# A change to a kernel

A Trainium2 kernel in Tile for eight cores. Each change is traced through the code before it is run; then its result is given, and at the end why.

## The inputs

From the reference program:

~~~python
kernel_name = 'mk_flamingo_gated_d1_seqx_r4_88210a'
~~~

The reference program's inputs, by name, type and shape, before any split over the cores:

~~~text
x: bfloat16 [4, 512, 512]
ctx_1024: bfloat16 [4, 512, 256]
g_xattn: bfloat16 [1]
g_ffn: bfloat16 [1]
L0_xattn_in_proj_w: bfloat16 [512, 256]
L0_xattn_conv_w: bfloat16 [512, 4]
L0_xattn_conv_b: bfloat16 [512]
L0_xattn_x_proj_w: bfloat16 [48, 512]
L0_xattn_dt_proj_w: bfloat16 [512, 16]
L0_xattn_dt_proj_b: bfloat16 [512]
L0_xattn_A_log: bfloat16 [512, 16]
L0_xattn_D: bfloat16 [512]
L0_ffn_gate_w: bfloat16 [8, 512]
L0_ffn_wd: bfloat16 [8, 128, 512]
L0_ffn_bd: bfloat16 [8, 128]
L0_ffn_wu: bfloat16 [8, 512, 128]
L0_ffn_bu: bfloat16 [8, 512]
L0_ffn_ws_d: bfloat16 [128, 512]
L0_ffn_bs_d: bfloat16 [128]
L0_ffn_ws_u: bfloat16 [512, 128]
L0_ffn_bs_u: bfloat16 [512]
~~~

## The kernel

This version passes the check below.

~~~python
import concourse.bass as bass
from concourse import mybir
from concourse.masks import make_identity
from concourse.libnrt import (
    PhysicalAddress,
    get_dma_mask_from_physical,
    logical_to_physical_core_id,
    TRN2_NUM_CORES_PER_NODE as NODE,
)
from concourse.kernels.custom_comms.operand import DstId, remote_transfer
AF = mybir.ActivationFunctionType
ALU = mybir.AluOpType
f32 = mybir.dt.float32
bf = mybir.dt.bfloat16
POOL = mybir.EngineType.Pool
P = 128
L = 512
NS = 16
TC = 256
NCH = L // TC
NB = TC // P
GRP = 4
def input_shard_spec():
    return {
        "x": (("core_a", "core_b"), None, None),
        "ctx_1024": (("core_a", "core_b"), None, None),
        "L0_xattn_dt_proj_w": ("hbm", None),
        "L0_xattn_dt_proj_b": ("hbm",),
        "L0_xattn_A_log": ("hbm", None),
        "L0_xattn_D": ("hbm",),
    }
def _engines(src, dst, want, taken=0):
    free = get_dma_mask_from_physical(src, dst) & ~taken
    es = [e for e in range(16) if free >> e & 1][:want]
    assert len(es) == want
    return sum(1 << e for e in es)
def kernel(tc, ins, outs):
    nc = tc.nc
    out = outs[0]
    x, ctx = ins["x"], ins["ctx_1024"]
    V, S, G, T = nc.vector, nc.scalar, nc.gpsimd, nc.tensor
    groups = [list(range(8))]
    pid = nc.sync.partition_id()
    par = pid % 2
    own = par * 256
    oth = 256 - own
    pidall = pid
    pids = nc.scalar.partition_id()
    pars = pids % 2
    owns = pars * 256
    oths = 256 - owns
    from contextlib import ExitStack
    with ExitStack() as es:
        cst = es.enter_context(tc.sbuf_pool(name="cst", bufs=1))
        wk = es.enter_context(tc.sbuf_pool(name="wk", bufs=2))
        hp = es.enter_context(tc.sbuf_pool(name="hp", bufs=12))
        atp = es.enter_context(tc.sbuf_pool(name="atp", bufs=32))
        hcp = es.enter_context(tc.sbuf_pool(name="hcp", bufs=4))
        psB = es.enter_context(tc.psum_pool(name="psB", bufs=3))
        psY = es.enter_context(tc.psum_pool(name="psY", bufs=2))
        psF = es.enter_context(tc.psum_pool(name="psF", bufs=3))
        def ftile(shape, dtype=f32):
            return psF.tile(shape, dtype, name="f", tag="f")
        def btile(shape, dtype=f32):
            return psB.tile(shape, dtype, name="pb", tag="pb")
        wz = cst.tile([P, 512], bf, name="wz")
        V.memset(wz[:], 0.0)
        ident = cst.tile([P, P], bf, name="ident")
        make_identity(nc, ident[:])
        identf = cst.tile([P, P], f32, name="identf")
        G.tensor_copy(out=identf[:], in_=ident[:])
        mhalf = cst.tile([P, 1], f32, name="mhalf")
        G.memset(mhalf[:], -0.5)
        ebase = cst.tile([P, 2, NS], f32, name="ebase")
        G.memset(ebase[:], 2.718281828459045)
        onesf = cst.tile([P, P], f32, name="onesf")
        G.memset(onesf[:], 1.0)
        W = ins["L0_xattn_in_proj_w"]
        CW = ins["L0_xattn_conv_w"]
        CB = ins["L0_xattn_conv_b"]
        XP = ins["L0_xattn_x_proj_w"]
        ctxT = cst.tile([P, 2, L], bf, name="ctxT")
        nc.sync.dma_start_transpose(out=ctxT[:], in_=ctx[0])
        WTs = []
        for i, o in enumerate((own, oth)):
            w_ = cst.tile([P, 2, 256], bf, name=f"WT{i}")
            nc.sync.dma_start_transpose(out=w_[:], in_=W[bass.ds(o, 256), :])
            WTs.append(w_)
        xp = cst.tile([48, 2, 256], bf, name="xp")
        cws, cbs = [], []
        for i, o in enumerate((owns, oths)):
            cw = cst.tile([P, 2, 4], bf, name=f"cw{i}")
            nc.scalar.dma_start(out=cw[:], in_=CW[bass.ds(o, 256), :].rearrange("(a p) k -> p a k", p=P))
            cws.append(cw)
        dtw = cst.tile([P, 2, 16], bf, name="dtw")
        nc.scalar.dma_start(out=dtw[:], in_=ins["L0_xattn_dt_proj_w"][:].rearrange("(a p) r -> p a r", p=P))
        for i, o in enumerate((owns, oths)):
            nc.scalar.dma_start(out=xp[:, i, :], in_=XP[:, bass.ds(o, 256)])
        for i, o in enumerate((owns, oths)):
            cb = cst.tile([P, 2], bf, name=f"cb{i}")
            nc.scalar.dma_start(out=cb[:], in_=CB[bass.ds(o, 256)].rearrange("(a p) -> p a", p=P))
            cbs.append(cb)
        gts = cst.tile([P, 2], bf, name="gts")
        alog = cst.tile([P, 2, NS], bf, name="alog")
        nc.gpsimd.dma_start(out=alog[:], in_=ins["L0_xattn_A_log"][:].rearrange("(a p) n -> p a n", p=P))
        dtb = cst.tile([P, 2], bf, name="dtb")
        nc.gpsimd.dma_start(out=dtb[:], in_=ins["L0_xattn_dt_proj_b"][:].rearrange("(a p) -> p a", p=P))
        nc.gpsimd.dma_start(out=gts[:, 0:1], in_=ins["g_xattn"][:].unsqueeze(0).to_broadcast([P, 1]))
        nc.gpsimd.dma_start(out=gts[:, 1:2], in_=ins["g_ffn"][:].unsqueeze(0).to_broadcast([P, 1]))
        dsk = cst.tile([P, 2], bf, name="dsk")
        nc.gpsimd.dma_start(out=dsk[:], in_=ins["L0_xattn_D"][:].rearrange("(a p) -> p a", p=P))
        xz = cst.tile([P, 2, 512], bf, name="xz")
        nc.scalar.dma_start(out=xz[:], in_=x[0, bass.ds(owns, 256), :].rearrange("(a p) l -> p a l", p=P))
        wdT = cst.tile([P, 4, 1152], bf, name="wdT")
        wuT = cst.tile([P, 1, 4608], bf, name="wuT")
        nc.sync.dma_start_transpose(out=wdT[:, :, 0:1024], in_=ins["L0_ffn_wd"][:].rearrange("e b d -> (e b) d"))
        nc.sync.dma_start_transpose(out=wdT[:, :, 1024:1152], in_=ins["L0_ffn_ws_d"][:])
        warm = psY.tile([P, 512], f32, name="py")
        def warmup(k):
            for _ in range(k):
                T.matmul(warm[:], wz[:, 0:P], wz[:], start=True, stop=True)
        warmup(14)
        cdg = []
        for a in range(4):
            cd_ = cst.tile([P, 4, P], bf, name=f"cdg{a}")
            eng = V if a < 2 else G
            eng.tensor_tensor(
                out=cd_[:],
                in0=ident[:].unsqueeze(1).to_broadcast([P, 4, P]),
                in1=cws[a // 2][:, a % 2, :].unsqueeze(2).to_broadcast([P, 4, P]),
                op=ALU.mult,
            )
            cdg.append(cd_)
        cbf = cst.tile([P, 4], f32, name="cbf")
        for i in range(2):
            V.tensor_copy(out=cbf[:, 2 * i : 2 * i + 2], in_=cbs[i][:])
        dtbf = cst.tile([P, 2], f32, name="dtbf")
        G.tensor_copy(out=dtbf[:], in_=dtb[:])
        nA = cst.tile([P, 2, NS], f32, name="nA")
        G.tensor_tensor(out=nA[:], in0=ebase[:], in1=alog[:], op=ALU.pow)
        G.tensor_scalar(out=nA[:], in0=nA[:], scalar1=-1.0, scalar2=None, op0=ALU.mult)
        tg = cst.tile([P, 2], f32, name="tg")
        ddiag = cst.tile([P, 2, P], bf, name="ddiag")
        G.tensor_tensor(
            out=ddiag[:],
            in0=ident[:].unsqueeze(1).to_broadcast([P, 2, P]),
            in1=dsk[:].unsqueeze(2).to_broadcast([P, 2, P]),
            op=ALU.mult,
        )
        dtwT = cst.tile([16, 256], bf, name="dtwT")
        pw = ftile([16, 256], bf)
        for a in range(2):
            T.transpose(pw[:, a * P : (a + 1) * P], dtw[:, a, :], ident[:])
        V.tensor_copy(out=dtwT[:], in_=pw[:])
        xpT = cst.tile([P, 4, 48], bf, name="xpT")
        px = ftile([P, 4, 48], bf)
        for a in range(4):
            T.transpose(px[:, a, :], xp[:, a // 2, (a % 2) * P : (a % 2 + 1) * P], ident[0:48, 0:48])
        V.tensor_copy(out=xpT[:], in_=px[:])
        WdT = cst.tile([P, 4, 256], bf, name="WdT")
        for i in range(2):
            pv = ftile([P, 2, 256])
            for a in range(2):
                T.matmul(pv[:, a, :], xp[0:16, i, a * P : (a + 1) * P], dtwT[:], start=True, stop=True)
            S.copy(out=WdT[:, 2 * i : 2 * i + 2, :], in_=pv[:])
        def ln_stats(src, tagn):
            st = wk.tile([P, 6], f32, name="st", tag=tagn + "s")
            V.bn_stats(out=st[:], in_=src)
            mv = wk.tile([P, 2], f32, name="mv", tag=tagn + "m")
            V.bn_aggr(out=mv[:], in_=st[:])
            ve = wk.tile([P, 1], f32, name="ve", tag=tagn + "e")
            V.tensor_scalar(out=ve[:], in0=mv[:, 1:2], scalar1=1e-5, scalar2=None, op0=ALU.add)
            rs = wk.tile([P, 1], f32, name="rs", tag=tagn + "r")
            G.tensor_tensor(out=rs[:], in0=ve[:], in1=mhalf[:], op=ALU.pow)
            nb = wk.tile([P, 1], f32, name="nb", tag=tagn + "n")
            V.scalar_tensor_tensor(out=nb[:], in0=mv[:, 0:1], scalar=-1.0, in1=rs[:], op0=ALU.mult, op1=ALU.mult)
            return rs, nb, mv
        xs = []
        for a in range(4):
            xs_ = cst.tile([P, 4 + L], bf, name=f"xs{a}")
            G.memset(xs_[:, 0:4], 0.0)
            xs.append(xs_)
        u = [cst.tile([P, L], bf, name=f"u{a}") for a in range(4)]
        S.activation(out=tg[:], in_=gts[:], func=AF.Tanh)
        def in_proj(a):
            pp = ftile([P, L])
            for k in range(2):
                T.matmul(pp[:], WTs[a // 2][:, k, (a % 2) * P : (a % 2 + 1) * P], ctxT[:, k, :], start=(k == 0), stop=(k == 1))
            V.tensor_copy(out=xs[a][:, 4:], in_=pp[:])
        def conv(a):
            pc = ftile([P, L])
            for k in range(4):
                T.matmul(pc[:], cdg[a][:, k, :], xs[a][:, 1 + k : 1 + k + L], start=(k == 0), stop=(k == 3))
            S.activation(out=u[a][:], in_=pc[:], func=AF.Silu, bias=cbf[:, a : a + 1])
        pd = [btile([P, L]) for _ in range(2)]
        pC = btile([16, L])
        def proj(k):
            for a in range(2):
                T.matmul(pd[a][:], WdT[:, k, a * P : (a + 1) * P], u[k][:], start=(k == 0), stop=(k == 3))
            T.matmul(pC[:], xpT[:, k, 32:48], u[k][:], start=(k == 0), stop=(k == 3))
        in_proj(0)
        in_proj(1)
        conv(0)
        in_proj(2)
        conv(1)
        proj(0)
        in_proj(3)
        conv(2)
        proj(1)
        conv(3)
        proj(2)
        sz = cst.tile([P, 2, 512], bf, name="sz")
        for a in range(2):
            rs, nb, _ = ln_stats(xz[:, a, :], "z")
            S.activation(out=sz[:, a, :], in_=xz[:, a, :], func=AF.Silu, scale=rs[:, 0:1], bias=nb[:, 0:1])
        proj(3)
        delta = [cst.tile([P, L], f32, name=f"delta{a}") for a in range(2)]
        du = [cst.tile([P, L], bf, name=f"du{a}") for a in range(2)]
        duT = [cst.tile([P, L // P, P], bf, name=f"duT{a}") for a in range(2)]
        for a in range(2):
            S.activation(out=delta[a][:], in_=pd[a][:], func=AF.Softplus, bias=dtbf[:, a : a + 1])
        cs = cst.tile([16, L], bf, name="cs")
        V.tensor_copy(out=cs[:], in_=pC[:])
        cd = nc.dram_tensor("cd", [NS, L], bf, kind="Internal")
        nc.sync.dma_start(out=cd[:], in_=cs[:])
        Cb = [[cst.tile([P, GRP, TC], bf, name=f"Cb{c}{g}") for g in range(NS // GRP)] for c in range(NCH)]
        def cload(c, g):
            nc.sync.dma_start(
                out=Cb[c][g][:],
                in_=cd[g * GRP : (g + 1) * GRP, c * TC : (c + 1) * TC].unsqueeze(0).to_broadcast([P, GRP, TC]),
            )
        for g in range(NS // GRP):
            cload(0, g)
        bt = cst.tile([P, L // P, NS, 2], bf, name="bt")
        pB = ftile([P, L // P, NS])
        for tb in range(L // P):
            for k in range(4):
                T.matmul(pB[:, tb, :], u[k][:, tb * P : (tb + 1) * P], xpT[:, k, 16:32], start=(k == 0), stop=(k == 3))
        V.tensor_copy(out=bt[:], in_=pB[:].unsqueeze(3).to_broadcast([P, L // P, NS, 2]))
        dgB = [[cst.tile([P, GRP, P], bf, name=f"dgB{tb}{g}") for g in range(NS // GRP)] for tb in range(L // P)]
        def mk_dgB(tb, g):
            V.tensor_tensor(
                out=dgB[tb][g][:].rearrange("p n (q r) -> p n q r", r=2),
                in0=ident[:].rearrange("p (q r) -> p q r", r=2).unsqueeze(1).to_broadcast([P, GRP, 64, 2]),
                in1=bt[:, tb, g * GRP : (g + 1) * GRP].unsqueeze(2).to_broadcast([P, GRP, 64, 2]),
                op=ALU.mult,
            )
        for j in range(NB):
            mk_dgB(j, 0)
        for a in range(2):
            V.tensor_tensor(out=du[a][:], in0=delta[a][:], in1=u[a][:], op=ALU.mult)
            pq = ftile([P, L // P, P], bf)
            for tb in range(L // P):
                T.transpose(pq[:, tb, :], du[a][:, tb * P : (tb + 1) * P], ident[:])
            (V.tensor_copy if a == 0 else S.copy)(out=duT[a][:], in_=pq[:])
        nc.sync.dma_start_transpose(out=wuT[:, :, 0:4096], in_=ins["L0_ffn_wu"][:].rearrange("e d b -> (e d) b"))
        nc.sync.dma_start_transpose(out=wuT[:, :, 4096:4608], in_=ins["L0_ffn_ws_u"][:])
        for g in range(NS // GRP):
            cload(1, g)
        xr = cst.tile([P, NCH, 512], bf, name="xr")
        nc.sync.dma_start(
            out=xr[:],
            in_=x[0].rearrange("(c h t) d -> h t c d", c=NCH, h=2)[bass.ds(par, 1)].squeeze(0),
        )
        gw = cst.tile([8, 512], bf, name="gw")
        nc.gpsimd.dma_start(out=gw[:], in_=ins["L0_ffn_gate_w"][:])
        bd9 = cst.tile([9, P], bf, name="bd9")
        nc.gpsimd.dma_start(out=bd9[0:8, :], in_=ins["L0_ffn_bd"][:])
        nc.gpsimd.dma_start(out=bd9[8:9, :], in_=ins["L0_ffn_bs_d"][:].unsqueeze(0))
        bu9 = cst.tile([9, 512], bf, name="bu9")
        nc.gpsimd.dma_start(out=bu9[0:8, :], in_=ins["L0_ffn_bu"][:])
        nc.gpsimd.dma_start(out=bu9[8:9, :], in_=ins["L0_ffn_bs_u"][:].unsqueeze(0))
        sel = cst.tile([9, 9, P], bf, name="sel")
        G.tensor_copy(out=sel[:], in_=ident[0:9, 0:9].unsqueeze(2).to_broadcast([9, 9, P]))
        szT = cst.tile([P, 4, 256], bf, name="szT")
        gwT = cst.tile([P, 4, 8], f32, name="gwT")
        S8 = cst.tile([P, 8], f32, name="S8")
        def late_setup():
            for tb in range(4):
                pz = ftile([P, 256], bf)
                for a in range(2):
                    T.transpose(pz[:, a * P : (a + 1) * P], sz[:, a, tb * P : (tb + 1) * P], ident[:])
                S.activation(out=szT[:, tb, :], in_=pz[:], func=AF.Copy, scale=tg[:, 0:1])
            pg = ftile([P, 4, 8], bf)
            for k in range(4):
                T.transpose(pg[:, k, :], gw[:, k * P : (k + 1) * P], ident[0:8, 0:8])
            S.copy(out=gwT[:], in_=pg[:])
            ps8 = ftile([P, 8])
            for k in range(4):
                T.matmul(ps8[:], onesf[:], gwT[:, k, :], start=(k == 0), stop=(k == 3))
            S.copy(out=S8[:], in_=ps8[:])
        hprev = [[None] * (NS // GRP) for _ in range(2)]
        pys = {}
        def ssm_start(c):
            py = psY.tile([P, NB, 256], f32, name="py")
            pys[c] = py
            for a in range(2):
                for j in range(NB):
                    tb = c * NB + j
                    T.matmul(
                        py[:, j, a * P : (a + 1) * P],
                        u[a][:, tb * P : (tb + 1) * P],
                        ddiag[:, a, :],
                        start=(a == 0 and j == 0),
                        stop=False,
                    )
        def ssm(c, a, g):
            py = pys[c]
            ts = slice(c * TC, (c + 1) * TC)
            fin = a == 1 and g == NS // GRP - 1
            h = hp.tile([P, GRP, TC], bf, name="h")
            hc = hcp.tile([P, GRP, TC], bf, name="hc")
            def reduce(i0, n):
                for i in range(i0, i0 + n):
                    for j in range(NB):
                        T.matmul(
                            py[:, j, a * P : (a + 1) * P],
                            hc[:, i, j * P : (j + 1) * P],
                            ident[:],
                            start=False,
                            stop=(fin and i == GRP - 1 and j == NB - 1),
                        )
            for q in range(GRP // 2):
                n0 = 2 * q
                pb = btile([P, 2, TC])
                for j in range(NB):
                    tb = c * NB + j
                    T.matmul(
                        pb[:, :, j * P : (j + 1) * P],
                        duT[a][:, tb, :],
                        dgB[tb][g][:, n0 : n0 + 2, :],
                        start=True,
                        stop=True,
                    )
                for i in range(n0, n0 + 2):
                    n = g * GRP + i
                    at = atp.tile([P, TC], f32, name="at")
                    S.activation(out=at[:], in_=delta[a][:, ts], func=AF.Exp, scale=nA[:, a, n : n + 1])
                    init = 0.0 if c == 0 else hprev[a][g][:, i, TC - 1 : TC]
                    V.tensor_tensor_scan(
                        out=h[:, i, :],
                        data0=at[:],
                        data1=pb[:, i - n0, :],
                        initial=init,
                        op0=ALU.mult,
                        op1=ALU.add,
                    )
                    if fin:
                        V.tensor_tensor(out=hc[:, i, :], in0=h[:, i, :], in1=Cb[c][g][:, i, :], op=ALU.mult)
                        reduce(i, 1)
            if not fin:
                G.tensor_tensor(out=hc[:], in0=h[:], in1=Cb[c][g][:], op=ALU.mult)
                reduce(0, GRP)
            hprev[a][g] = h
        def gate_y(c):
            yg = wk.tile([P, NB, 256], bf, name="yg")
            V.tensor_tensor(out=yg[:], in0=pys[c][:], in1=szT[:, c * NB : (c + 1) * NB, :], op=ALU.mult)
            return yg
        def exchange(c, yg):
            rx, sem = rxs[c], cc.sems[c]
            if True:
                for arm in tc.SwitchCoreId([POOL], n=4 * NODE):
                    me = arm.logical % 8
                    first = arm.logical - me
                    base = me - me % 2
                    tr, taken = [], 0
                    for j in range(2):
                        ph = logical_to_physical_core_id(first + base + j, arm.node_id_4, trn_type="TRN2")
                        pa = PhysicalAddress.from_phys(ph)
                        m = _engines(arm.pa.phys, ph, 8, taken)
                        taken |= m
                        tr.append(
                            remote_transfer(
                                dst_ids=[DstId(rid=pa.rid, pnc=pa.pnc)],
                                dma_engine_mask=m,
                                remote_sem=sem.sem,
                                src=yg[:, j, :],
                                dst=rx[:, (me % 2) * 256 : (me % 2 + 1) * 256],
                            )
                        )
                    cc.remote_dma_fused(tr)
                cc.wait_inc(sem, 16, acquire=[rx[:]])
            return rx
        def ffn(c, rx, alloc, early):
            x2 = wk.tile([P, 512], f32, name="x2")
            V.tensor_tensor(out=x2[:], in0=xr[:, c, :], in1=rx[:], op=ALU.add)
            phs = {}
            def bias(grp):
                n = 4 if grp < 2 else 1
                ph = alloc([P, n, P])
                T.matmul(ph[:], bd9[:], sel[:, grp * 4 : grp * 4 + n, :], start=True, stop=False)
                phs[grp] = ph
            if early:
                for grp in range(3):
                    bias(grp)
            rs, nb, mv = ln_stats(x2[:], "f")
            xn = wk.tile([P, 512], bf, name="xn")
            S.activation(out=xn[:, 0:256], in_=x2[:, 0:256], func=AF.Identity, scale=rs[:, 0:1], bias=nb[:, 0:1])
            V.tensor_scalar(out=xn[:, 256:512], in0=x2[:, 256:512], scalar1=rs[:, 0:1], scalar2=nb[:, 0:1], op0=ALU.mult, op1=ALU.add)
            pf = ftile([P, 4, P])
            for k in range(4):
                T.transpose(pf[:, k, :], x2[:, k * P : (k + 1) * P], identf[:])
            x2T = wk.tile([P, 4, P], f32, name="x2T")
            S.copy(out=x2T[:], in_=pf[:])
            pT = ftile([P, 4, P], bf)
            for k in range(4):
                T.transpose(pT[:, k, :], xn[:, k * P : (k + 1) * P], ident[:])
            xnT = wk.tile([P, 4, P], bf, name="xnT")
            V.tensor_copy(out=xnT[:], in_=pT[:])
            def down(grp):
                if not early:
                    bias(grp)
                ph = phs[grp]
                for i, e in enumerate(range(grp * 4, min(grp * 4 + 4, 9))):
                    for k in range(4):
                        T.matmul(ph[:, i, :], wdT[:, k, e * P : (e + 1) * P], xnT[:, k, :], start=False, stop=(k == 3 and e in (3, 7, 8)))
            down(0)
            plg = ftile([P, 8])
            for k in range(4):
                T.matmul(plg[:], x2T[:, k, :], gwT[:, k, :], start=(k == 0), stop=(k == 3))
            down(1)
            nm = wk.tile([P, 1], f32, name="nm")
            V.tensor_scalar(out=nm[:], in0=mv[:, 0:1], scalar1=-1.0, scalar2=None, op0=ALU.mult)
            lg = wk.tile([P, 8], f32, name="lg")
            V.scalar_tensor_tensor(out=lg[:], in0=S8[:], scalar=nm[:, 0:1], in1=plg[:], op0=ALU.mult, op1=ALU.add)
            m8 = wk.tile([P, 8], f32, name="m8")
            V.max(out=m8[:], in_=lg[:])
            hb = wk.tile([P, 1], f32, name="hb")
            V.tensor_scalar(out=hb[:], in0=m8[:, 0:1], scalar1=m8[:, 1:2], scalar2=-0.5, op0=ALU.add, op1=ALU.mult)
            lc = wk.tile([P, 8], f32, name="lc")
            V.tensor_scalar(out=lc[:], in0=lg[:], scalar1=hb[:, 0:1], scalar2=rs[:, 0:1], op0=ALU.add, op1=ALU.mult)
            tnh = wk.tile([P, 8], f32, name="tnh")
            S.activation(out=tnh[:], in_=lc[:], func=AF.Tanh)
            V.tensor_scalar(out=tnh[:], in0=tnh[:], scalar1=1.0, scalar2=0.5, op0=ALU.add, op1=ALU.mult)
            cmb = wk.tile([P, 9], bf, name="cmb")
            G.memset(cmb[:, 8:9], 1.0)
            V.scalar_tensor_tensor(out=cmb[:, 0:8], in0=lg[:], scalar=m8[:, 1:2], in1=tnh[:], op0=ALU.is_ge, op1=ALU.mult)
            ges = []
            for grp in (0, 1):
                ge = wk.tile([P, 4, P], bf, name=f"ge{grp}")
                S.activation(out=ge[:], in_=phs[grp][:], func=AF.Gelu)
                ges.append(ge)
            down(2)
            pcT = ftile([9, P], bf)
            T.transpose(pcT[:], cmb[:], ident[:])
            cT = wk.tile([9, P], bf, name="cT")
            V.tensor_copy(out=cT[:], in_=pcT[:])
            hT = [wk.tile([P, 4 if grp < 2 else 1, P], bf, name=f"hT{grp}") for grp in range(3)]
            pbcs = []
            for grp in range(2):
                pbc = ftile([P, 4, P])
                for i in range(4):
                    T.matmul(pbc[:, i, :], sel[:, grp * 4 + i, :], cT[:], start=True, stop=True)
                pbcs.append(pbc)
            for grp in (0, 1):
                V.tensor_tensor(out=hT[grp][:], in0=ges[grp][:], in1=pbcs[grp][:], op=ALU.mult)
            S.activation(out=hT[2][:], in_=phs[2][:], func=AF.Gelu)
            po = ftile([P, 512])
            T.matmul(po[:], cT[:], bu9[:], start=True, stop=False)
            for e in (8, 0, 1, 2, 3, 4, 5, 6, 7):
                T.matmul(po[:], hT[e // 4][:, e % 4, :], wuT[:, 0, e * 512 : (e + 1) * 512], start=False, stop=(e == 7))
            fo = wk.tile([P, 512], bf, name="fo")
            V.scalar_tensor_tensor(out=fo[:], in0=po[:], scalar=tg[:, 1:2], in1=x2[:], op0=ALU.mult, op1=ALU.add)
            return fo
        def gather(c, fo):
            R, sem = Rs[c], cc.sems[NCH + c]
            if True:
                for arm in tc.SwitchCoreId([POOL], n=4 * NODE):
                    me = arm.logical % 8
                    first = arm.logical - me
                    ph = logical_to_physical_core_id(first, arm.node_id_4, trn_type="TRN2")
                    pa = PhysicalAddress.from_phys(ph)
                    cc.remote_dma_fused(
                        [
                            remote_transfer(
                                dst_ids=[DstId(rid=pa.rid, pnc=pa.pnc)],
                                dma_engine_mask=_engines(arm.pa.phys, ph, 8),
                                remote_sem=sem.sem,
                                src=fo[:],
                                dst=R[:, me, :],
                            )
                        ]
                    )
                    if me == 0:
                        cc.wait_inc(sem, 64, acquire=[R[:]])
            with tc.If(pidall == 0):
                ov = out.rearrange("b (c h t) d -> c h t b d", c=NCH, h=2)
                rv = R[:].rearrange("p (b h) d -> h p b d", h=2)
                for hh in range(2):
                    nc.sync.dma_start(out=ov[c, hh], in_=rv[hh])
        rxs = [cst.tile([P, 512], bf, name=f"rx{c}") for c in range(NCH)]
        Rs = [cst.tile([P, 8, 512], bf, name=f"R{c}") for c in range(NCH)]
        cc = es.enter_context(
            tc.collective(replica_groups=groups, shared_outs=[t[:] for t in rxs + Rs], sems=2 * NCH)
        )
        NG = NS // GRP
        order = [(a, g) for a in range(2) for g in range(NG)]
        ssm_start(0)
        for a, g in order:
            ssm(0, a, g)
            if a == 0 and g + 1 < NG:
                for j in range(NB):
                    mk_dgB(j, g + 1)
            if a == 0 and g == 1:
                late_setup()
            if a == 1:
                for j in range(NB):
                    mk_dgB(NB + j, g)
        yg = gate_y(0)
        ssm_start(1)
        ssm(1, 0, 0)
        rx = exchange(0, yg)
        ssm(1, 0, 1)
        ssm(1, 0, 2)
        ssm(1, 0, 3)
        fo0 = ffn(0, rx, ftile, False)
        for g in range(NG):
            ssm(1, 1, g)
        yg = gate_y(1)
        rx = exchange(1, yg)
        gather(0, fo0)
        fo1 = ffn(1, rx, btile, True)
        gather(1, fo1)
~~~

## The check

Each version is built for the chip and then run in the instruction-level simulator with its race detector on. The run must end, and the outputs must be finite and agree with the reference within bounds. A version can fail by a data race, a semaphore race, a deadlock, NaN or inf, wrong values, a read of memory that it has not written, or a refusal by the build. The simulator fills memory that was never written with NaN and refuses most reads of bytes that still belong to an earlier tile. Tile gives a tile its slot at its first write; tiles of one tag take their slots in the order in which the code first writes them, while other ready work may be reordered; a deadlock over slots is found when the kernel is built.

## Change 1, to the kernel above

~~~diff
--- before.py
+++ after.py
@@ -53,12 +53,13 @@
     with ExitStack() as es:
         cst = es.enter_context(tc.sbuf_pool(name="cst", bufs=1))
         wk = es.enter_context(tc.sbuf_pool(name="wk", bufs=2))
-        hp = es.enter_context(tc.sbuf_pool(name="hp", bufs=12))
-        atp = es.enter_context(tc.sbuf_pool(name="atp", bufs=32))
-        hcp = es.enter_context(tc.sbuf_pool(name="hcp", bufs=4))
+        hp = es.enter_context(tc.sbuf_pool(name="hp", bufs=11))
+        atp = es.enter_context(tc.sbuf_pool(name="atp", bufs=20))
+        hcp = es.enter_context(tc.sbuf_pool(name="hcp", bufs=6))
         psB = es.enter_context(tc.psum_pool(name="psB", bufs=3))
         psY = es.enter_context(tc.psum_pool(name="psY", bufs=2))
         psF = es.enter_context(tc.psum_pool(name="psF", bufs=3))
+        es.enter_context(tc.manual_schedule())
         def ftile(shape, dtype=f32):
             return psF.tile(shape, dtype, name="f", tag="f")
         def btile(shape, dtype=f32):
@@ -67,14 +68,13 @@
         V.memset(wz[:], 0.0)
         ident = cst.tile([P, P], bf, name="ident")
         make_identity(nc, ident[:])
-        identf = cst.tile([P, P], f32, name="identf")
-        G.tensor_copy(out=identf[:], in_=ident[:])
+        xs = []
+        for a in range(4):
+            xs_ = cst.tile([P, 4 + L], bf, name=f"xs{a}")
+            G.memset(xs_[:, 0:4], 0.0)
+            xs.append(xs_)
         mhalf = cst.tile([P, 1], f32, name="mhalf")
         G.memset(mhalf[:], -0.5)
-        ebase = cst.tile([P, 2, NS], f32, name="ebase")
-        G.memset(ebase[:], 2.718281828459045)
-        onesf = cst.tile([P, P], f32, name="onesf")
-        G.memset(onesf[:], 1.0)
         W = ins["L0_xattn_in_proj_w"]
         CW = ins["L0_xattn_conv_w"]
         CB = ins["L0_xattn_conv_b"]
@@ -86,16 +86,16 @@
             w_ = cst.tile([P, 2, 256], bf, name=f"WT{i}")
             nc.sync.dma_start_transpose(out=w_[:], in_=W[bass.ds(o, 256), :])
             WTs.append(w_)
+        dtw = cst.tile([P, 2, 16], bf, name="dtw")
+        nc.scalar.dma_start(out=dtw[:], in_=ins["L0_xattn_dt_proj_w"][:].rearrange("(a p) r -> p a r", p=P))
         xp = cst.tile([48, 2, 256], bf, name="xp")
+        for i, o in enumerate((owns, oths)):
+            nc.scalar.dma_start(out=xp[:, i, :], in_=XP[:, bass.ds(o, 256)])
         cws, cbs = [], []
         for i, o in enumerate((owns, oths)):
             cw = cst.tile([P, 2, 4], bf, name=f"cw{i}")
             nc.scalar.dma_start(out=cw[:], in_=CW[bass.ds(o, 256), :].rearrange("(a p) k -> p a k", p=P))
             cws.append(cw)
-        dtw = cst.tile([P, 2, 16], bf, name="dtw")
-        nc.scalar.dma_start(out=dtw[:], in_=ins["L0_xattn_dt_proj_w"][:].rearrange("(a p) r -> p a r", p=P))
-        for i, o in enumerate((owns, oths)):
-            nc.scalar.dma_start(out=xp[:, i, :], in_=XP[:, bass.ds(o, 256)])
         for i, o in enumerate((owns, oths)):
             cb = cst.tile([P, 2], bf, name=f"cb{i}")
             nc.scalar.dma_start(out=cb[:], in_=CB[bass.ds(o, 256)].rearrange("(a p) -> p a", p=P))
@@ -110,7 +110,7 @@
         dsk = cst.tile([P, 2], bf, name="dsk")
         nc.gpsimd.dma_start(out=dsk[:], in_=ins["L0_xattn_D"][:].rearrange("(a p) -> p a", p=P))
         xz = cst.tile([P, 2, 512], bf, name="xz")
-        nc.scalar.dma_start(out=xz[:], in_=x[0, bass.ds(owns, 256), :].rearrange("(a p) l -> p a l", p=P))
+        nc.sync.dma_start(out=xz[:], in_=x[0, bass.ds(own, 256), :].rearrange("(a p) l -> p a l", p=P))
         wdT = cst.tile([P, 4, 1152], bf, name="wdT")
         wuT = cst.tile([P, 1, 4608], bf, name="wuT")
         nc.sync.dma_start_transpose(out=wdT[:, :, 0:1024], in_=ins["L0_ffn_wd"][:].rearrange("e b d -> (e b) d"))
@@ -119,7 +119,21 @@
         def warmup(k):
             for _ in range(k):
                 T.matmul(warm[:], wz[:, 0:P], wz[:], start=True, stop=True)
-        warmup(14)
+        warmup(10)
+        aexp = cst.tile([P, 2, NS], f32, name="aexp")
+        S.activation(out=aexp[:], in_=alog[:], func=AF.Exp)
+        nA = cst.tile([P, 2, NS], f32, name="nA")
+        junk = cst.tile([P, 2], f32, name="junk")
+        S.activation(out=junk[:], in_=wz[:, 0:2], func=AF.Silu)
+        dtwT = cst.tile([16, 256], bf, name="dtwT")
+        pw = ftile([16, 256], bf)
+        for a in range(2):
+            T.transpose(pw[:, a * P : (a + 1) * P], dtw[:, a, :], ident[:])
+        V.tensor_copy(out=dtwT[:], in_=pw[:])
+        xpT = cst.tile([P, 4, 48], bf, name="xpT")
+        px = ftile([P, 4, 48], bf)
+        for a in range(4):
+            T.transpose(px[:, a, :], xp[:, a // 2, (a % 2) * P : (a % 2 + 1) * P], ident[0:48, 0:48])
         cdg = []
         for a in range(4):
             cd_ = cst.tile([P, 4, P], bf, name=f"cdg{a}")
@@ -131,15 +145,9 @@
                 op=ALU.mult,
             )
             cdg.append(cd_)
-        cbf = cst.tile([P, 4], f32, name="cbf")
-        for i in range(2):
-            V.tensor_copy(out=cbf[:, 2 * i : 2 * i + 2], in_=cbs[i][:])
         dtbf = cst.tile([P, 2], f32, name="dtbf")
         G.tensor_copy(out=dtbf[:], in_=dtb[:])
-        nA = cst.tile([P, 2, NS], f32, name="nA")
-        G.tensor_tensor(out=nA[:], in0=ebase[:], in1=alog[:], op=ALU.pow)
-        G.tensor_scalar(out=nA[:], in0=nA[:], scalar1=-1.0, scalar2=None, op0=ALU.mult)
-        tg = cst.tile([P, 2], f32, name="tg")
+        G.tensor_scalar(out=nA[:], in0=aexp[:], scalar1=-1.0, scalar2=None, op0=ALU.mult)
         ddiag = cst.tile([P, 2, P], bf, name="ddiag")
         G.tensor_tensor(
             out=ddiag[:],
@@ -147,18 +155,13 @@
             in1=dsk[:].unsqueeze(2).to_broadcast([P, 2, P]),
             op=ALU.mult,
         )
-        dtwT = cst.tile([16, 256], bf, name="dtwT")
-        pw = ftile([16, 256], bf)
-        for a in range(2):
-            T.transpose(pw[:, a * P : (a + 1) * P], dtw[:, a, :], ident[:])
-        V.tensor_copy(out=dtwT[:], in_=pw[:])
-        xpT = cst.tile([P, 4, 48], bf, name="xpT")
-        px = ftile([P, 4, 48], bf)
-        for a in range(4):
-            T.transpose(px[:, a, :], xp[:, a // 2, (a % 2) * P : (a % 2 + 1) * P], ident[0:48, 0:48])
+        cbf = cst.tile([P, 4], f32, name="cbf")
+        for i in range(2):
+            G.tensor_copy(out=cbf[:, 2 * i : 2 * i + 2], in_=cbs[i][:])
         V.tensor_copy(out=xpT[:], in_=px[:])
+        tg = cst.tile([P, 2], f32, name="tg")
         WdT = cst.tile([P, 4, 256], bf, name="WdT")
-        for i in range(2):
+        def wprod(i):
             pv = ftile([P, 2, 256])
             for a in range(2):
                 T.matmul(pv[:, a, :], xp[0:16, i, a * P : (a + 1) * P], dtwT[:], start=True, stop=True)
@@ -175,13 +178,7 @@
             nb = wk.tile([P, 1], f32, name="nb", tag=tagn + "n")
             V.scalar_tensor_tensor(out=nb[:], in0=mv[:, 0:1], scalar=-1.0, in1=rs[:], op0=ALU.mult, op1=ALU.mult)
             return rs, nb, mv
-        xs = []
-        for a in range(4):
-            xs_ = cst.tile([P, 4 + L], bf, name=f"xs{a}")
-            G.memset(xs_[:, 0:4], 0.0)
-            xs.append(xs_)
         u = [cst.tile([P, L], bf, name=f"u{a}") for a in range(4)]
-        S.activation(out=tg[:], in_=gts[:], func=AF.Tanh)
         def in_proj(a):
             pp = ftile([P, L])
             for k in range(2):
@@ -198,21 +195,31 @@
             for a in range(2):
                 T.matmul(pd[a][:], WdT[:, k, a * P : (a + 1) * P], u[k][:], start=(k == 0), stop=(k == 3))
             T.matmul(pC[:], xpT[:, k, 32:48], u[k][:], start=(k == 0), stop=(k == 3))
+        sz = cst.tile([P, 2, 512], bf, name="sz")
+        zst = []
+        def zstat(a):
+            zst.append(ln_stats(xz[:, a, :], "z"))
+        def zsilu(a):
+            rs, nb, _ = zst[a]
+            S.activation(out=sz[:, a, :], in_=xz[:, a, :], func=AF.Silu, scale=rs[:, 0:1], bias=nb[:, 0:1])
         in_proj(0)
         in_proj(1)
+        wprod(0)
+        wprod(1)
         conv(0)
         in_proj(2)
         conv(1)
         proj(0)
         in_proj(3)
+        S.activation(out=tg[:], in_=gts[:], func=AF.Tanh)
+        zstat(0)
+        zstat(1)
         conv(2)
+        zsilu(0)
         proj(1)
         conv(3)
         proj(2)
-        sz = cst.tile([P, 2, 512], bf, name="sz")
-        for a in range(2):
-            rs, nb, _ = ln_stats(xz[:, a, :], "z")
-            S.activation(out=sz[:, a, :], in_=xz[:, a, :], func=AF.Silu, scale=rs[:, 0:1], bias=nb[:, 0:1])
+        zsilu(1)
         proj(3)
         delta = [cst.tile([P, L], f32, name=f"delta{a}") for a in range(2)]
         du = [cst.tile([P, L], bf, name=f"du{a}") for a in range(2)]
@@ -247,12 +254,13 @@
             )
         for j in range(NB):
             mk_dgB(j, 0)
-        for a in range(2):
+        def mk_du(a):
             V.tensor_tensor(out=du[a][:], in0=delta[a][:], in1=u[a][:], op=ALU.mult)
             pq = ftile([P, L // P, P], bf)
             for tb in range(L // P):
                 T.transpose(pq[:, tb, :], du[a][:, tb * P : (tb + 1) * P], ident[:])
             (V.tensor_copy if a == 0 else S.copy)(out=duT[a][:], in_=pq[:])
+        mk_du(0)
         nc.sync.dma_start_transpose(out=wuT[:, :, 0:4096], in_=ins["L0_ffn_wu"][:].rearrange("e d b -> (e d) b"))
         nc.sync.dma_start_transpose(out=wuT[:, :, 4096:4608], in_=ins["L0_ffn_ws_u"][:])
         for g in range(NS // GRP):
@@ -270,6 +278,10 @@
         bu9 = cst.tile([9, 512], bf, name="bu9")
         nc.gpsimd.dma_start(out=bu9[0:8, :], in_=ins["L0_ffn_bu"][:])
         nc.gpsimd.dma_start(out=bu9[8:9, :], in_=ins["L0_ffn_bs_u"][:].unsqueeze(0))
+        identf = cst.tile([P, P], f32, name="identf")
+        G.tensor_copy(out=identf[:], in_=ident[:])
+        onesf = cst.tile([P, P], f32, name="onesf")
+        G.memset(onesf[:], 1.0)
         sel = cst.tile([9, 9, P], bf, name="sel")
         G.tensor_copy(out=sel[:], in_=ident[0:9, 0:9].unsqueeze(2).to_broadcast([9, 9, P]))
         szT = cst.tile([P, 4, 256], bf, name="szT")
@@ -304,54 +316,73 @@
                         start=(a == 0 and j == 0),
                         stop=False,
                     )
-        def ssm(c, a, g):
-            py = pys[c]
-            ts = slice(c * TC, (c + 1) * TC)
+        units = [(c, a, g) for c in range(NCH) for a in range(2) for g in range(NS // GRP)]
+        NPAIR = 2 * len(units)
+        pbs, hs, hcs = {}, {}, {}
+        def bmm(k):
+            if k >= NPAIR:
+                return
+            c, a, g = units[k // 2]
+            n0 = 2 * (k % 2)
+            pb = btile([P, 2, TC])
+            for j in range(NB):
+                tb = c * NB + j
+                T.matmul(
+                    pb[:, :, j * P : (j + 1) * P],
+                    duT[a][:, tb, :],
+                    dgB[tb][g][:, n0 : n0 + 2, :],
+                    start=True,
+                    stop=True,
+                )
+            pbs[k] = pb
+        ats = {}
+        def exps(k):
+            if k >= NPAIR:
+                return
+            c, a, g = units[k // 2]
+            for i in range(2):
+                n = g * GRP + 2 * (k % 2) + i
+                at = atp.tile([P, TC], f32, name="at")
+                S.activation(
+                    out=at[:], in_=delta[a][:, c * TC : (c + 1) * TC], func=AF.Exp, scale=nA[:, a, n : n + 1]
+                )
+                ats[k, i] = at
+        def scans(k):
+            c, a, g = units[k // 2]
+            if k % 2 == 0:
+                hs[c, a, g] = hp.tile([P, GRP, TC], bf, name="h")
+                hcs[c, a, g] = hcp.tile([P, GRP, TC], bf, name="hc")
+            h = hs[c, a, g]
+            for i in range(2):
+                m = 2 * (k % 2) + i
+                V.tensor_tensor_scan(
+                    out=h[:, m, :],
+                    data0=ats[k, i][:],
+                    data1=pbs[k][:, i, :],
+                    initial=0.0 if c == 0 else hs[0, a, g][:, m, TC - 1 : TC],
+                    op0=ALU.mult,
+                    op1=ALU.add,
+                )
+        def cmul(eng, k, i0, n):
+            c, a, g = units[k]
+            eng.tensor_tensor(
+                out=hcs[c, a, g][:, i0 : i0 + n, :],
+                in0=hs[c, a, g][:, i0 : i0 + n, :],
+                in1=Cb[c][g][:, i0 : i0 + n, :],
+                op=ALU.mult,
+            )
+        def reduce(k, i0=0, n=GRP):
+            c, a, g = units[k]
             fin = a == 1 and g == NS // GRP - 1
-            h = hp.tile([P, GRP, TC], bf, name="h")
-            hc = hcp.tile([P, GRP, TC], bf, name="hc")
-            def reduce(i0, n):
-                for i in range(i0, i0 + n):
-                    for j in range(NB):
-                        T.matmul(
-                            py[:, j, a * P : (a + 1) * P],
-                            hc[:, i, j * P : (j + 1) * P],
-                            ident[:],
-                            start=False,
-                            stop=(fin and i == GRP - 1 and j == NB - 1),
-                        )
-            for q in range(GRP // 2):
-                n0 = 2 * q
-                pb = btile([P, 2, TC])
+            for i in range(i0, i0 + n):
                 for j in range(NB):
-                    tb = c * NB + j
                     T.matmul(
-                        pb[:, :, j * P : (j + 1) * P],
-                        duT[a][:, tb, :],
-                        dgB[tb][g][:, n0 : n0 + 2, :],
-                        start=True,
-                        stop=True,
+                        pys[c][:, j, a * P : (a + 1) * P],
+                        hcs[c, a, g][:, i, j * P : (j + 1) * P],
+                        ident[:],
+                        start=False,
+                        stop=(fin and i == GRP - 1 and j == NB - 1),
                     )
-                for i in range(n0, n0 + 2):
-                    n = g * GRP + i
-                    at = atp.tile([P, TC], f32, name="at")
-                    S.activation(out=at[:], in_=delta[a][:, ts], func=AF.Exp, scale=nA[:, a, n : n + 1])
-                    init = 0.0 if c == 0 else hprev[a][g][:, i, TC - 1 : TC]
-                    V.tensor_tensor_scan(
-                        out=h[:, i, :],
-                        data0=at[:],
-                        data1=pb[:, i - n0, :],
-                        initial=init,
-                        op0=ALU.mult,
-                        op1=ALU.add,
-                    )
-                    if fin:
-                        V.tensor_tensor(out=hc[:, i, :], in0=h[:, i, :], in1=Cb[c][g][:, i, :], op=ALU.mult)
-                        reduce(i, 1)
-            if not fin:
-                G.tensor_tensor(out=hc[:], in0=h[:], in1=Cb[c][g][:], op=ALU.mult)
-                reduce(0, GRP)
-            hprev[a][g] = h
         def gate_y(c):
             yg = wk.tile([P, NB, 256], bf, name="yg")
             V.tensor_tensor(out=yg[:], in0=pys[c][:], in1=szT[:, c * NB : (c + 1) * NB, :], op=ALU.mult)
@@ -381,7 +412,7 @@
                     cc.remote_dma_fused(tr)
                 cc.wait_inc(sem, 16, acquire=[rx[:]])
             return rx
-        def ffn(c, rx, alloc, early):
+        def ffn(c, rx, alloc, early, res):
             x2 = wk.tile([P, 512], f32, name="x2")
             V.tensor_tensor(out=x2[:], in0=xr[:, c, :], in1=rx[:], op=ALU.add)
             phs = {}
@@ -393,7 +424,9 @@
             if early:
                 for grp in range(3):
                     bias(grp)
+            yield
             rs, nb, mv = ln_stats(x2[:], "f")
+            yield
             xn = wk.tile([P, 512], bf, name="xn")
             S.activation(out=xn[:, 0:256], in_=x2[:, 0:256], func=AF.Identity, scale=rs[:, 0:1], bias=nb[:, 0:1])
             V.tensor_scalar(out=xn[:, 256:512], in0=x2[:, 256:512], scalar1=rs[:, 0:1], scalar2=nb[:, 0:1], op0=ALU.mult, op1=ALU.add)
@@ -402,11 +435,13 @@
                 T.transpose(pf[:, k, :], x2[:, k * P : (k + 1) * P], identf[:])
             x2T = wk.tile([P, 4, P], f32, name="x2T")
             S.copy(out=x2T[:], in_=pf[:])
+            yield
             pT = ftile([P, 4, P], bf)
             for k in range(4):
                 T.transpose(pT[:, k, :], xn[:, k * P : (k + 1) * P], ident[:])
             xnT = wk.tile([P, 4, P], bf, name="xnT")
             V.tensor_copy(out=xnT[:], in_=pT[:])
+            yield
             def down(grp):
                 if not early:
                     bias(grp)
@@ -419,6 +454,7 @@
             for k in range(4):
                 T.matmul(plg[:], x2T[:, k, :], gwT[:, k, :], start=(k == 0), stop=(k == 3))
             down(1)
+            yield
             nm = wk.tile([P, 1], f32, name="nm")
             V.tensor_scalar(out=nm[:], in0=mv[:, 0:1], scalar1=-1.0, scalar2=None, op0=ALU.mult)
             lg = wk.tile([P, 8], f32, name="lg")
@@ -435,17 +471,20 @@
             cmb = wk.tile([P, 9], bf, name="cmb")
             G.memset(cmb[:, 8:9], 1.0)
             V.scalar_tensor_tensor(out=cmb[:, 0:8], in0=lg[:], scalar=m8[:, 1:2], in1=tnh[:], op0=ALU.is_ge, op1=ALU.mult)
+            yield
             ges = []
             for grp in (0, 1):
                 ge = wk.tile([P, 4, P], bf, name=f"ge{grp}")
                 S.activation(out=ge[:], in_=phs[grp][:], func=AF.Gelu)
                 ges.append(ge)
             down(2)
+            yield
             pcT = ftile([9, P], bf)
             T.transpose(pcT[:], cmb[:], ident[:])
             cT = wk.tile([9, P], bf, name="cT")
             V.tensor_copy(out=cT[:], in_=pcT[:])
             hT = [wk.tile([P, 4 if grp < 2 else 1, P], bf, name=f"hT{grp}") for grp in range(3)]
+            yield
             pbcs = []
             for grp in range(2):
                 pbc = ftile([P, 4, P])
@@ -454,14 +493,16 @@
                 pbcs.append(pbc)
             for grp in (0, 1):
                 V.tensor_tensor(out=hT[grp][:], in0=ges[grp][:], in1=pbcs[grp][:], op=ALU.mult)
+            yield
             S.activation(out=hT[2][:], in_=phs[2][:], func=AF.Gelu)
             po = ftile([P, 512])
             T.matmul(po[:], cT[:], bu9[:], start=True, stop=False)
             for e in (8, 0, 1, 2, 3, 4, 5, 6, 7):
                 T.matmul(po[:], hT[e // 4][:, e % 4, :], wuT[:, 0, e * 512 : (e + 1) * 512], start=False, stop=(e == 7))
+            yield
             fo = wk.tile([P, 512], bf, name="fo")
             V.scalar_tensor_tensor(out=fo[:], in0=po[:], scalar=tg[:, 1:2], in1=x2[:], op0=ALU.mult, op1=ALU.add)
-            return fo
+            res.append(fo)
         def gather(c, fo):
             R, sem = Rs[c], cc.sems[NCH + c]
             if True:
@@ -481,8 +522,11 @@
                             )
                         ]
                     )
-                    if me == 0:
-                        cc.wait_inc(sem, 64, acquire=[R[:]])
+        def collect(c):
+            R, sem = Rs[c], cc.sems[NCH + c]
+            for arm in tc.SwitchCoreId([POOL], n=4 * NODE):
+                if arm.logical % 8 == 0:
+                    cc.wait_inc(sem, 64, acquire=[R[:]])
             with tc.If(pidall == 0):
                 ov = out.rearrange("b (c h t) d -> c h t b d", c=NCH, h=2)
                 rv = R[:].rearrange("p (b h) d -> h p b d", h=2)
@@ -494,30 +538,64 @@
             tc.collective(replica_groups=groups, shared_outs=[t[:] for t in rxs + Rs], sems=2 * NCH)
         )
         NG = NS // GRP
-        order = [(a, g) for a in range(2) for g in range(NG)]
+        HALF = NPAIR // 2
+        EA = 4
+        LAG = 4
+        for k in range(EA):
+            exps(k)
         ssm_start(0)
-        for a, g in order:
-            ssm(0, a, g)
-            if a == 0 and g + 1 < NG:
-                for j in range(NB):
-                    mk_dgB(j, g + 1)
-            if a == 0 and g == 1:
+        bmm(0)
+        bmm(1)
+        res0 = []
+        f0 = None
+        for k in range(NPAIR):
+            exps(k + EA)
+            bmm(k + 2)
+            scans(k)
+            u_ = k // 2
+            if k == 1:
+                mk_du(1)
+            if k == 8:
                 late_setup()
-            if a == 1:
-                for j in range(NB):
-                    mk_dgB(NB + j, g)
-        yg = gate_y(0)
-        ssm_start(1)
-        ssm(1, 0, 0)
-        rx = exchange(0, yg)
-        ssm(1, 0, 1)
-        ssm(1, 0, 2)
-        ssm(1, 0, 3)
-        fo0 = ffn(0, rx, ftile, False)
-        for g in range(NG):
-            ssm(1, 1, g)
+            if k % 2 == 0:
+                if k < 6:
+                    for j in range(NB):
+                        mk_dgB(j, u_ + 1)
+                elif 8 <= k < 16:
+                    for j in range(NB):
+                        mk_dgB(NB + j, u_ - 4)
+            if k % 2 == 1 and k < NPAIR - 1:
+                cmul(G, u_, 0, GRP)
+            r = k - LAG
+            if r >= 0 and r % 2 == 1:
+                reduce(r // 2)
+            if k == HALF + 4:
+                yg = gate_y(0)
+                rx = exchange(0, yg)
+            if k == HALF:
+                ssm_start(1)
+            if k == HALF + 6:
+                f0 = ffn(0, rx, ftile, False, res0)
+            if f0 is not None and k < NPAIR - 1:
+                next(f0, None)
+        for r in range(NPAIR - LAG, NPAIR):
+            if r % 2 == 1 and r < NPAIR - 1:
+                reduce(r // 2)
+        for i in range(GRP):
+            cmul(V, len(units) - 1, i, 1)
+            reduce(len(units) - 1, i, 1)
         yg = gate_y(1)
         rx = exchange(1, yg)
-        gather(0, fo0)
-        fo1 = ffn(1, rx, btile, True)
-        gather(1, fo1)
+        for _ in f0:
+            pass
+        gather(0, res0[0])
+        res1 = []
+        f1 = ffn(1, rx, btile, True, res1)
+        next(f1)
+        next(f1)
+        next(f1)
+        collect(0)
+        for _ in f1:
+            pass
+        gather(1, res1[0])
+        collect(1)
~~~

### Trace

1. Hunks in order.
 - Pools: `hp` 12→11, `atp` 32→20, `hcp` 4→6; `tc.manual_schedule()` is entered.
 - Setup: the `xs` pads move up; `identf` and `onesf` move down; `ebase` goes.
 - Loads: `dtw` and `xp` go before `cws`; `xz` moves to the sync queue with `own`.
 - `warmup(10)`; `nA` now comes from `aexp`; a `junk` Silu is added; `pw`/`px` transposes move before `cdg`; `cbf` moves to G.
 - `wprod`, `zstat`, `zsilu` replace inline code; `tg` Tanh moves.
 - `mk_du` is a function; only `mk_du(0)` runs in place.
 - `ssm` splits into `bmm`, `exps`, `scans`, `cmul`, `reduce`, with tags `pb`, `at`, `h`, `hc`.
 - `ffn` becomes a generator; `collect` splits off `gather`.
 - The main loop runs k = 0..31 over pairs, with EA = 4 and LAG = 4.

2. SBUF space. `h` and `hc` tiles are [128, 4, 256] bf16, 2048 bytes per partition; `at` is 256 fp32, 1024 bytes. The change is -2048 + 4096 - 12288 = -10240 bytes. `aexp` replaces `ebase` at the same 128 bytes and `junk` adds 32 (8 bytes, padded). Space shrinks.

3. `nA`. Previously e^alog by `pow`, then times -1. Now `S.activation(out=aexp[:], in_=alog[:], func=AF.Exp)` followed by `G.tensor_scalar(out=nA[:], in0=aexp[:], scalar1=-1.0, ...)`. `alog` is loaded earlier by the gpsimd DMA. Same value up to table error. `junk` reads `wz`, which `V.memset(wz[:], 0.0)` writes first.

4. Early moved reads. `wprod(i)` reads `xp` and `dtwT`, both written above, and is called before `conv(0)`; `proj(0)`, the first reader of `WdT`, comes after both calls. `cbf` is written before `conv(0)`, on G from SBUF to SBUF, which is legal. `tg` is written before `late_setup` reads it. `zst` holds two stat sets; tags `zs`..`zn` have two slots for exactly two calls, and `zsilu(1)` reads the second. These are in order.

5. PSUM pool `psB`, three banks. `pd[0]`, `pd[1]`, `pC` take all three; their readers (two Softplus, one copy to `cs`) are written before `bmm(0)`. Then `bmm(0)`, `bmm(1)`, and `bmm(2)` at k = 0 fill the slots again. `bmm(3)` at k = 1 needs the slot of pair 0, whose readers are `scans(0)` at k = 0, earlier in V order. A middle trip, k = 15: `bmm(17)` waits for `scans(14)`, already issued at k = 14. No cycle there.

6. PSUM pool `psY`, two banks: `warm`, `py` of chunk 0, then `py` of chunk 1 at k = 16 taking the bank of `warm`. `gate_y(0)` at k = 20 needs `reduce(7)`, issued when r = 15, that is k = 19. It is written before the gate.

7. Slots of `h`, `at`, `hc`. Unit u+11 first writes `h` at k = 2u+22, while the last reader of unit u in chunk 0 is the scan of unit u+8, ending at k = 2u+17. For `at`, 20 slots are 10 pairs and at most about 5 pairs are live. `hc` of unit u is read by `reduce(u)` at k = 2u+5, and its slot is taken again at k = 2u+13. None of these can lock.

8. `mk_du(1)` at k = 1 writes `duT[1]`. The first reader is unit 4, pair 8, called as `bmm(8)` at k = 6. Written first.

9. `dgB` deserves the same trip. Before the loop, `for j in range(NB): mk_dgB(j, 0)` writes only `dgB[0][0]` and `dgB[1][0]`. In the loop, at even k below 6, `mk_dgB(j, u_ + 1)` writes group 1 at k = 0, group 2 at k = 2, group 3 at k = 4. Does each write stand before its first read?
 - k = 0: the body begins `exps(k + EA)`, `bmm(k + 2)`, `scans(k)`. `bmm(2)` takes `units[2 // 2]` = units[1] = (0, 0, 1), so g = 1. It issues matmuls with moving operand `dgB[tb][g][:, n0 : n0 + 2, :]`, tb = 0 and 1, g = 1.
 - `mk_dgB(0, 1)` and `mk_dgB(1, 1)` come after that, lower in the same trip.
 - k = 2: `bmm(4)` is units[2], g = 2; `mk_dgB(j, 2)` follows it.
 - k = 4: `bmm(6)` reads g = 3 ahead of its write.

10. Is there another writer of `dgB[0][1]`? `mk_dgB` is the only one, and the one call before the loop has g = 0. The old code ran `mk_dgB(j, g + 1)` at the end of `ssm(0, 0, g)`, and the matmuls of the next group came in the next call, so the write led. The new prefetch distance of two pairs, one whole group, moves the read ahead of it. Dependencies come from the order of accesses in the code: the matmul finds no earlier write to wait for, and the later V write becomes a write after read. On any schedule the PE reads tiles with no contents.

11. Chunk 1 rows: `mk_dgB(2 + j, u_ - 4)` runs at k = 8, 10, 12, 14 for groups 0..3. The first reader is `bmm(16)` at k = 14, group 0, written at k = 8. Those are well ahead, as are the a = 1 reads of chunk 0 from k = 6 onward.

12. Exchange, briefly. On G, `exchange(0)` at k = 20 sends before it waits, so pair partners cannot hold each other. `exchange(1)`, then `gather(0)`, then two steps of `f1` containing a G `pow`, then `collect(0)`: every core reaches `gather(0)` without waiting on core 0. Semaphores are one per chunk and phase. `res0[0]` is filled by draining `f0`.

13. Weighing. The slots, banks and semaphores traced close. The reads in step 9 do not: `bmm(2)` at k = 0 reads `dgB[0][1]` and `dgB[1][1]` before any instruction writes them, with certainty. Since Tile gives a tile a slot at its first write, the tile would not even have one at that read. The forecast is a failure by reading never-written memory; NaN downstream or a complaint at build time would be the same fault under another name.

Verdict before the run: it reads memory that it has not written, or goes out of bounds (chance of passing: 3 in 100).

### Result

The version read memory that it had not written, or went out of bounds.

~~~text
concourse.bass_interp.WorkerFailure: Worker process crashed during simulation: 1 (exit code 1), 2 (exit code 1), 3 (exit code 1), 4 (exit code 1), 5 (exit code 1), 6 (exit code 1), 7 (exit code 1), 8 (exit code 1)
Worker 1 raised RuntimeError: Attempt to read data for sbuf tensor dgB01_355 (id: 75) accessed memory that's uninitialized
(The other workers' errors are in this exception's `raised`, and on stderr.)
~~~

## Trying a fix

Step 9 already found this fault. The message's `dgB01_355` is the tile named `dgB{tb}{g}` with tb = 0 and g = 1, which `bmm(2)` reads at k = 0; workers 1 to 8 all crash because every core runs that trip. Each group has to be written above its prefetched matmul.

~~~diff
--- before.py
+++ after.py
@@ -551,11 +551,5 @@
         for k in range(NPAIR):
             exps(k + EA)
-            bmm(k + 2)
-            scans(k)
             u_ = k // 2
-            if k == 1:
-                mk_du(1)
-            if k == 8:
-                late_setup()
             if k % 2 == 0:
                 if k < 6:
@@ -565,4 +559,10 @@
                     for j in range(NB):
                         mk_dgB(NB + j, u_ - 4)
+            bmm(k + 2)
+            scans(k)
+            if k == 1:
+                mk_du(1)
+            if k == 8:
+                late_setup()
             if k % 2 == 1 and k < NPAIR - 1:
                 cmul(G, u_, 0, GRP)
~~~

Groups 1, 2 and 3 of chunk 0 are now written at k = 0, 2 and 4, just above `bmm(2)`, `bmm(4)` and `bmm(6)`; chunk 1 keeps its lead. The writes need only `ident` and `bt`, both ready before the loop, and no tile, bank or byte is added, so no slot cycle appears. The remaining risk is a fault hidden behind the first, in the split `ffn` or in `collect`; their slots and counts trace clean. Chance of passing: 89 in 100.

The patched version passed the check.

The run confirms that the move closes the uninitialized read and that no second fault stood behind it in the check; the patched version was not run on a chip. It cures the fault. In chunk 0 the writes of groups 1 to 3 now stand directly before the `bmm` that first reads them, so that matmul waits for them. Chunk 1's writes moved too, ahead of `scans(k)` on V, though their lead was already enough.

## Why change 1 failed

The deciding rule comes from the language's tracking of accesses: a read depends only on writes traced before it, so a write traced later is merely a write after read and supplies nothing. Before the change, `mk_dgB(j, g + 1)` stood between `ssm(0, 0, g)` and `ssm(0, 0, g + 1)`, whose matmuls are the first to read that group. On a chip the matmul would multiply whatever bytes lay there into `pb` and the scans: wrong numbers (not run).

The trace in hindsight. Steps 9 and 10 decided it, and they hold. False or loose words:
- Step 12, "sends before it waits": by default `cc.wait_inc` only declares a count and holds no engine.
- Step 12, "two steps of `f1`": three `next(f1)` calls precede `collect(0)`; the `pow` is in the second.
- Step 12, "without waiting on core 0": core 1's `x2` reads an `rx` half that core 0 sends, and `gather(0)` sends what is computed from it.
- Step 13, "would not even have one": that holds for the scheduling at the build only; the kernel built, and in the run the simulator's refusal names a placed tensor.

The result settles that the build does not refuse such a read; it says nothing of step 12's exchanges. The patched version keeps those lines and passed.

To carry over. When a loop is software-pipelined so that a consumer runs some trips ahead, recount for every trip, and for the reads moved ahead of the loop, whether each operand's producer still stands before the prefetched read.
